# A change to a kernel

A Trainium2 kernel in raw Bass. Each change is traced through the code before it is run; then its result is given, and at the end why.

## The inputs

The reference program's inputs, by name, type and shape:

~~~text
L0_attn_x: float32 [32, 512, 256]
L0_attn_W_in: float32 [1024, 256]
L0_attn_conv_w: float32 [512, 1, 4]
L0_attn_conv_b: float32 [512]
L0_attn_W_x: float32 [129, 512]
L0_attn_A_log: float32 [64]
L0_attn_D: float32 [512]
L0_attn_W_out: float32 [256, 512]
L0_ffn_gate_w: float32 [256, 8]
L0_ffn_gate_b: float32 [8]
L0_ffn_expert_w: float32 [8, 256, 256]
L0_ffn_expert_b: float32 [8, 256]
~~~

## The kernel

This version passes the check below. Parts that the changes do not touch are left out, as marked.

~~~python
from contextlib import ExitStack
import numpy as np
import concourse.bass as bass
from concourse import mybir
P = 128
F32 = mybir.dt.float32
F32R = mybir.dt.float32r
BF16 = mybir.dt.bfloat16
I32 = mybir.dt.int32
U8 = mybir.dt.uint8
ALU = mybir.AluOpType
ACT = mybir.ActivationFunctionType
AX = mybir.AxisListType
EPS = 1e-5
L = 512
DM = 256
DI = 512
DS = 64
DC = 4
E = 8
KB = L // P
QB = 2 * KB
KD = DM // P
CD = DI // P
LEVELS = 7
MAPS = LEVELS + 2
XS_W = DM + 1
NO_TOKEN = 1 << 20
PROJ = 2 * KD + 4 * CD
STAGE_B, STAGE_C = 21, 12
STAGE = STAGE_B + STAGE_C
B_LOGIT, B_BC, B_CT, B_LGT, B_BT, B_EXP, B_RANK = 0, 2, 5, 6, 7, 8, 20
C_TRA, C_XA, C_XB, C_TRB = 21, 25, 27, 29
LEV = 2 * LEVELS
YOUT = 2 * CD + 4
SOFTPLUS = 14
ROUTE = 10
KX = 4
TILE_RING = 8
TURN_AHEAD = 3
UNITS = [(0, 0, 0), (0, 0, 1), (0, 1, 1), (0, 1, 0), (0, 2, 0), (0, 2, 1), (0, 3, 1), (0, 3, 0),
         (1, 0, 0), (1, 0, 1), (1, 1, 1), (1, 1, 0), (1, 2, 0), (1, 2, 1), (1, 3, 0), (1, 3, 1)]
LAG = 2
X_UNIT = [UNITS.index((v // CD, v % CD, 0)) for v in range(2 * CD)]
OF_KIND = [sum(1 for w in UNITS[:u + 1] if w[2] == UNITS[u][2]) for u in range(4 * CD)]
TURNS = 2 * KD
DONE = TURNS + 2 * CD
def shape_constants():
    t = np.arange(P)
    smap = np.zeros((P, MAPS, P), np.float32)
    mask = np.zeros((P, LEVELS, P // 2), np.float32)
    src, dst = t[:, None], t[None, :]
    for l in range(LEVELS):
        h = 1 << l
# ... lines 55 to 63 left out
    code = np.tile(E - np.arange(E, dtype=np.float32), QB)
    reset = np.tile((np.arange(QB) > 0).astype(np.float32), E)
    return smap.reshape(P, -1), mask.reshape(P, -1), ident, upper, code, reset
class Pair:
    def __init__(self, i, off):
        self.i, self.off, self.par = i, off, off % 2
    def plus(self, d):
        return Pair(self.i, self.off + d)
    def count(self, per, k):
        return self.i * (2 * per) + (self.off * per + k)
    def visits(self, per, k=0):
        return self.i * per + (self.off // 2 * per + k)
def after(eng, sem, value):
    if not isinstance(value, int) or value > 0:
        eng.wait_ge(sem, value)
def pass_waits(eng, sem):
    eng.sem_inc(sem, 1)
class Chain:
    def __init__(self, eng, sem, pair, per):
        self.eng, self.sem, self.pair, self.per, self.k = eng, sem, pair, per, 0
    def did(self, ins):
        ins.then_inc(self.sem, 1)
        self.k += 1
    def last(self):
        after(self.eng, self.sem, self.pair.count(self.per, self.k))
def mamba_moe(nc, x, w_in, w_x, w_out, conv, a_row, gate_w, gate_b, ew, eb, smap, mask, ident_d, upper_d,
              rows_d, out):
    T = x.shape[0]
    NPAIR = T // (P * QB)
    CAP = T + P
    DUMMY = E * CAP
    NR = DUMMY + P
    NT = T // P + E
    assert NPAIR % 2 == 0 and NPAIR >= 6 and NT % TILE_RING == 0
    xs_dram = nc.dram_tensor("xs_dram", [NR, XS_W], F32, kind="Internal").ap()
    rs_dram = nc.dram_tensor("rs_dram", [NR, DM], F32, kind="Internal").ap()
    x_pair = x.rearrange("(n q p) d -> n p q d", p=P, q=QB)
    with ExitStack() as ctx:
        def sb(name, shape, dt=F32):
            return ctx.enter_context(nc.sbuf_tensor(name, shape, dt))
        def sb_two(name, shape, other, other_shape):
            at = nc.sbuf_base
            return sb(name, shape), nc.alloc_sbuf_tensor_at(other, other_shape, F32R, offset=at)
        def sem(name):
            return ctx.enter_context(nc.semaphore(name))
        def banks(name):
            return [ctx.enter_context(nc.psum_tensor(f"{name}{i}", [P, 512], F32)) for i in range(2)]
        xn = [sb(f"xn{i}", [P, QB, XS_W]) for i in range(2)]
        stats = sb("stats", [P, QB, 6])
        mv = sb("mv", [P, QB, 2])
# ... lines 114 to 135 left out
        res = sb("res", [P, QB, DM])
# ... lines 137 to 158 left out
        ident = sb("ident", [P, P])
        rows = sb("rows", [P, rows_d.shape[1]])
        upper = sb("upper", [P, P], BF16)
        ones = sb("ones", [P, P], BF16)
# ... lines 163 to 170 left out
        tile_no = rows[:, 152:152 + NT]
        pad_row = rows[:, 152 + NT:160 + NT]
        gm_flat, fac_flat = (v[:, :, :].rearrange("p a n -> p (a n)") for v in (gm, fac))
        w_stage = gm_flat[:, 0:KD * 2 * DI].rearrange("p (k n) -> p k n", k=KD)
        g_stage = gm_flat[:, KD * 2 * DI:KD * (2 * DI + E)].rearrange("p (k n) -> p k n", k=KD)
        wo_stage = gm_flat[:, KD * (2 * DI + E):KD * (2 * DI + E) + CD * DM].rearrange("p (c n) -> p c n", c=CD)
        up_stage, smap_stage = fac_flat[:, 0:P], fac_flat[:, P:P + MAPS * P]
        mask_stage = fac_flat[:, 2 * P + MAPS * P:2 * P + MAPS * P + LEVELS * P // 2]
        small_loaded, win_loaded, large_loaded, win_split, large_ready, pool_consts = map(
            sem, ("small_loaded", "win_loaded", "large_loaded", "win_split", "large_ready", "pool_consts"))
        x_loaded = [sem(f"x_loaded{i}") for i in range(2)]
        xs_sent = [sem(f"xs_sent{i}") for i in range(2)]
        rs_sent = [sem(f"rs_sent{i}") for i in range(2)]
        res_loaded = sem("res_loaded")
        ln_stats, ln_mv, var_ready, rstd_ready, xn_ready = map(
            sem, ("ln_stats", "ln_mv", "var_ready", "rstd_ready", "xn_ready"))
        proj_full, proj_done, hi_ready = map(sem, ("proj_full", "proj_done", "hi_ready"))
        tap_ready, conv_step, z_done, xc_ready = map(sem, ("tap_ready", "conv_step", "z_done", "xc_ready"))
        stage_full, stage_copied = map(sem, ("stage_full", "stage_copied"))
        level_full, level_done, gm_cleared = map(sem, ("level_full", "level_done", "gm_cleared"))
        yout_full, yout_done, gated = map(sem, ("yout_full", "yout_done", "gated"))
        softplus_step, exp_ready, dta_ready, split_ready = map(
            sem, ("softplus_step", "exp_ready", "dta_ready", "split_ready"))
        bdt_ready, bdtc_ready, diag_ready, kq_ready, kx_step = map(
            sem, ("bdt_ready", "bdtc_ready", "diag_ready", "kq_ready", "kx_step"))
        route_step, counted, pos_ready = map(sem, ("route_step", "counted", "pos_ready"))
        free_early = gz[0][:, :, :, :].rearrange("p a b n -> p (a b n)")
        free_late = xc[1][:, :, :, :].rearrange("p a b n -> p (a b n)")
        ew_sb = xc[0][:, :, :, :].rearrange("p a b n -> p (a b n)")
        eb_sb = free_early[:, 0:E * DM]
        tmp = [free_early[:, E * DM + r * NT:E * DM + (r + 1) * NT] for r in range(7)]
        zero = free_early[:, E * DM + 7 * NT:E * DM + 7 * NT + XS_W]
        xs_t = [xn[0][:, r, :] for r in range(TILE_RING)]
        rs_t = [free_late[:, r * DM:(r + 1) * DM] for r in range(TILE_RING)]
        xt_t = [free_late[:, (TILE_RING + r) * DM:(TILE_RING + r + 1) * DM] for r in range(4)]
        prod = yout_bank + level_bank
        turned = proj_bank + stage_bank
        tok_i = [pos[0][:, r:r + 1] for r in range(TILE_RING)]
        signal = sb("signal", [1, 8])
        pad_i = sb("pad_i", [P, E], I32)
        tile_i = sb("tile_i", [1, 3 * NT], I32)
        cnt_i = sb("cnt_i", [P, E], I32)
        table_step, table_ready, pads_ready, pads_sent = map(
            sem, ("table_step", "table_ready", "pads_ready", "pads_sent"))
        ew_loaded = sem("ew_loaded")
        wout_split, y_gated, y_high = map(sem, ("wout_split", "y_gated", "y_high"))
        dve_passed, pool_passed = map(sem, ("dve_passed", "pool_passed"))
        a_exp = sem("a_exp")
        xs_got = [sem(f"xs_got{r}") for r in range(TILE_RING)]
        rs_got = [sem(f"rs_got{r}") for r in range(TILE_RING)]
        out_sent = [sem(f"out_sent{r}") for r in range(TILE_RING)]
        t_turned, t_copied, t_product, t_biased, t_tok, t_sum = map(
            sem, ("t_turned", "t_copied", "t_product", "t_biased", "t_tok", "t_sum"))
        def of_tiles(engine, first, most):
            return nc.values_load_multi_w_load_instructions(tile_i[0:1, bass.ds(first, TILE_RING)], engines=[engine],
                                                            min_val=0, max_val=most)[1]
        def of_tile(engine, at, most):
            return nc.values_load_multi_w_load_instructions(tile_i[0:1, at:at + 1], engines=[engine],
                                                            min_val=0, max_val=most)[1][0]
        block = ctx.enter_context(nc.Block())
        def blk(ap, ab, j):
            return ap[:, :, ab, j * P:(j + 1) * P]
        @block.sync
        def _(sp_eng):
            sp_eng.dma_start(xn[0][:, :, 0:DM], x_pair[0]).then_inc(x_loaded[0], 16)
            small = [(ident[:, :], ident_d), (rows[:, :], rows_d), (a_neg[:, :], a_row), (gb[:, :], gate_b),
                     (convs[:, :, :], conv.rearrange("(c p) n -> p c n", p=P)),
                     (g_stage, gate_w.rearrange("(k p) n -> p k n", p=P))]
            for dst, src in small:
                sp_eng.dma_start(dst, src).then_inc(small_loaded, 16)
            sp_eng.dma_start(w_stage, w_in.rearrange("(k p) n -> p k n", p=P)).then_inc(win_loaded, 16)
            large = [(wx[:, :, :], w_x.rearrange("(c p) n -> p c n", p=P)),
                     (wo_stage, w_out.rearrange("(c p) n -> p c n", p=P)),
                     (up_stage, upper_d), (smap_stage, smap), (mask_stage, mask)]
            for dst, src in large:
                sp_eng.dma_start(dst, src).then_inc(large_loaded, 16)
            sp_eng.dma_start(xn[1][:, :, 0:DM], x_pair[1]).then_inc(x_loaded[1], 16)
            sp_eng.dma_start(res[:, :, :], x_pair[0]).then_inc(res_loaded, 16)
            def pair_loads(n):
                nxt = n.plus(2)
                after(sp_eng, xs_sent[n.par], n.visits(16 * QB, 16 * QB))
                sp_eng.dma_start(xn[n.par][:, :, 0:DM], x_pair[nxt.i * 2 + nxt.off]).then_inc(x_loaded[n.par], 16)
                after(sp_eng, rs_sent[n.par], n.visits(16 * QB, 16 * QB))
                sp_eng.dma_start(res[:, :, :], x_pair[n.i * 2 + n.off + 1]).then_inc(res_loaded, 16)
            with sp_eng.Fori(0, NPAIR // 2 - 1) as i:
                pair_loads(Pair(i, 0))
                pair_loads(Pair(i, 1))
            after(sp_eng, rs_sent[0], 16 * QB * (NPAIR // 2))
            sp_eng.dma_start(res[:, :, :], x_pair[NPAIR - 1]).then_inc(res_loaded, 16)
            sp_eng.wait_ge(yout_done, YOUT * (NPAIR - 1))
            sp_eng.dma_start(ew_sb.rearrange("p (e k n) -> p e k n", e=E, k=KD),
                             ew.rearrange("e (k p) n -> p e k n", p=P)).then_inc(ew_loaded, 16)
            sp_eng.dma_start(eb_sb, eb).then_inc(ew_loaded, 16)
            for par in range(2):
                sp_eng.wait_ge(xs_sent[par], 16 * QB * (NPAIR // 2))
            sp_eng.wait_ge(pads_sent, 32 * (E + 1))
            sp_eng.wait_ge(table_ready, 1)
            def load_xs(row, r):
                sp_eng.dma_start(xs_t[r], xs_dram[bass.ds(row, P), :]).then_inc(xs_got[r], 16)
            def load_rs(row, r):
                sp_eng.dma_start(rs_t[r], rs_dram[bass.ds(row, P), :]).then_inc(rs_got[r], 16)
            row = of_tiles(mybir.EngineType.SP, 0, NR - P)
            for r in range(TILE_RING):
                load_xs(row[r], r)
            for par in range(2):
                sp_eng.wait_ge(rs_sent[par], 16 * QB * (NPAIR // 2))
            for r in range(TILE_RING):
                load_rs(row[r], r)
            with sp_eng.Fori(0, NT // TILE_RING - 1) as i:
                row = of_tiles(mybir.EngineType.SP, i * TILE_RING + TILE_RING, NR - P)
                for r in range(TILE_RING):
                    sp_eng.wait_ge(out_sent[r], i * 16 + 16)
                    load_xs(row[r], r)
                    load_rs(row[r], r)
        @block.tensor
        def _(pe):
            class Use:
                def __init__(self, banks, full, done):
                    self.banks, self.full, self.done = banks, full, done
                def begin(self, pair, per, k):
                    after(pe, self.done, pair.count(per, k - 1))
                    return self.banks[(pair.off * per + k) % 2]
            def proj_begin(m, k):
                at, w = (k - 2, m) if k >= 2 else (k - 2 + PROJ, m.plus(-1))
                u = at - TURNS
                if u >= 0 and UNITS[u][2]:
                    after(pe, z_done, w.count(2 * CD, OF_KIND[u]))
                else:
                    after(pe, proj_done, w.count(DONE, TURNS + OF_KIND[u] if u >= 0 else at + 1))
                return proj_bank[k % 2]
            stage = Use(stage_bank, stage_full, stage_copied)
            level = Use(level_bank, level_full, level_done)
            yout = Use(yout_bank, yout_full, yout_done)
            def turn_x(m, ab, k):
                u = ab * KD + k
# ... lines 306 to 344 left out
            def turn_states(m, u, src):
                ps = stage.begin(m, STAGE, u)
                for j in range(KB):
                    ins = pe.transpose(ps[:, j * P:(j + 1) * P], src[:, 2 * j:2 * j + 2, :], ident[:, :])
                ins.then_inc(stage_full, 1)
# ... lines 350 to 420 left out
            def step(n, do_ab, do_cd):
                m = n.plus(1)
                if do_ab:
                    turn_x(m, 0, 0), turn_x(m, 0, 1)
                if do_cd:
                    for j in range(KB):
                        turn_xc(n, 0, j)
                if do_ab:
                    turn_x(m, 1, 0), turn_x(m, 1, 1)
                for u in range(8):
                    if do_cd and u < LEVELS:
                        score(n, 0, u)
                    if do_ab:
                        project(m, u)
                if do_cd:
                    cross(n, 0), cross(n, 1)
                for u in range(8):
                    if do_ab:
                        project(m, 8 + u)
                    if do_cd and u < LEVELS:
                        score(n, 1, u)
                    if do_cd and u % 2:
                        product_y(n, 0, u // 2)
                if do_cd:
                    for j in range(KB):
                        turn_xc(n, 1, j)
                if do_ab:
                    logits(m, 0), logits(m, 1)
                if do_cd:
                    product_y(n, 1, 0), product_y(n, 1, 1)
                if do_ab:
                    for g in range(3):
                        token_products(m, g)
                if do_cd:
                    product_y(n, 1, 2), product_y(n, 1, 3)
                if do_ab:
                    after(pe, stage_copied, m.count(STAGE, B_BC + 3))
                    turn_states(m, B_CT, bc[:, 1, :, :])
                    turn_logits(m)
                    after(pe, bdt_ready, m.count(1, 1))
                    turn_states(m, B_BT, bdt)
                for e in range(12):
                    if do_ab:
                        exponents(m, e)
                    if do_cd and e % 4 == 3:
                        product_out(n, e // 4)
                if do_ab:
                    rank(m)
                if do_cd:
                    product_out(n, 3)
# ... lines 471 to 481 left out
            def turn_tile(t):
                pe.wait_ge(xs_got[t % TILE_RING], t // TILE_RING * 16 + 16)
                ps, x_t = turned[t % 4], xs_t[t % TILE_RING]
                pe.transpose(ps[:, 0:P], x_t[:, 0:P], ident[:, :])
                pe.transpose(ps[:, P:2 * P], x_t[:, P:2 * P], ident[:, :]).then_inc(t_turned, 1)
            def tile_column(t):
                return of_tile(mybir.EngineType.PE, NT + t, (E - 1) * KD * DM)
            col = [tile_column(t) for t in range(TILE_RING)]
            pe.wait_ge(stage_copied, STAGE * NPAIR)
            for t in range(TURN_AHEAD):
                turn_tile(t)
            for t in range(NT):
                if t + TURN_AHEAD < NT:
                    turn_tile(t + TURN_AHEAD)
                pe.wait_ge(t_copied, t + 1)
                pe.wait_ge(t_sum, t + 1)
                for k in range(KD):
                    ins = pe.matmul(prod[t % 4][:, 0:DM], xt_t[t % 4][:, k * P:(k + 1) * P],
                                    ew_sb[:, bass.ds(col[t % TILE_RING] + k * DM, DM)], start=(k == 0), stop=(k == KD - 1))
                ins.then_inc(t_product, 1)
                if t + TILE_RING < NT:
                    col[t % TILE_RING] = tile_column(t + TILE_RING)
        @block.scalar
        def _(act):
            def staged(pair, k, out_ap, in_ap, fn=ACT.Copy, **kw):
                after(act, stage_full, pair.count(STAGE, k + 1))
                act.activation(out_ap, in_ap, fn, **kw).then_inc(stage_copied, 1)
            def bank(pair, k):
                return stage_bank[(pair.off * STAGE + k) % 2]
            def high_part(m, u):
                after(act, proj_full, m.count(PROJ, u + 1))
                act.activation(xt_hi[:, u % KD, u // KD, :], proj_bank[u % 2][:, :], ACT.Copy).then_inc(hi_ready, 1)
# ... lines 514 to 523 left out
            def silu_x(m, v):
                after(act, proj_done, m.count(DONE, TURNS + OF_KIND[X_UNIT[v]]))
                part = xc[m.par][:, v % CD, v // CD, :]
                act.activation(part, part, ACT.Silu).then_inc(xc_ready, 1)
            def units(m, us):
                for u in us:
                    unit(m, u)
                    for v in range(2 * CD):
                        if X_UNIT[v] == u - LAG:
                            silu_x(m, v)
            def gated_high(n, ab, c):
                after(act, y_gated, n.count(2 * CD, ab * CD + c + 1))
                act.activation(gy_hi[n.par][:, c, ab, :], gz[n.par][:, c, ab, :], ACT.Copy).then_inc(y_high, 1)
# ... lines 537 to 544 left out
            def step(n, do_ab, do_cd):
                m = n.plus(1)
                if do_ab:
                    high_part(m, 0), high_part(m, 1)
                if do_cd:
                    for j in range(KB):
                        staged(n, C_TRA + j, xct[:, j, :], bank(n, C_TRA + j)[:, :])
                if do_ab:
                    high_part(m, 2), high_part(m, 3)
                    units(m, range(8))
                if do_cd:
                    cross_copy(n, 0), cross_copy(n, 1)
                if do_ab:
                    units(m, range(8, 11))
                for c in range(CD):
                    if do_cd and c < CD - 1:
                        gated_high(n, 0, c)
                    if do_ab:
                        units(m, range(11 + 2 * c, min(13 + 2 * c, 16)))
                if do_ab:
                    for v in range(2 * CD):
                        if X_UNIT[v] > 15 - LAG:
                            silu_x(m, v)
                if do_cd:
                    for j in range(KB):
                        staged(n, C_TRB + j, xct[:, j, :], bank(n, C_TRB + j)[:, :])
                if do_ab:
                    w = 2 * DS + 1
                    after(act, bdtc_ready, m.plus(-1).count(1, 1))
                    for ab in range(2):
                        staged(m, B_LOGIT + ab, lgt[:, ab, :], bank(m, B_LOGIT + ab)[0:E, :], ACT.Identity, bias=gb[:, :])
                if do_cd:
                    gated_high(n, 0, CD - 1)
                if do_ab:
                    for g in range(3):
                        nq = min(3, QB - 3 * g)
                        after(act, stage_full, m.count(STAGE, B_BC + g + 1))
                        ps = bank(m, B_BC + g)[:, 0:nq * w].rearrange("p (q n) -> p q n", n=w)
                        for t in range(2):
                            act.activation(bc[:, t, 3 * g:3 * g + nq, :], ps[:, :, t * DS:(t + 1) * DS], ACT.Copy)
                        act.activation(raw_dt[:, 3 * g:3 * g + nq], ps[:, :, 2 * DS], ACT.Copy).then_inc(stage_copied, 1)
                    after(act, softplus_step, m.count(SOFTPLUS, 1))
                    act.activation(sp[1][:, :], sp[0][:, :], ACT.Exp).then_inc(exp_ready, 1)
                if do_cd:
                    gated_high(n, 1, 0), gated_high(n, 1, 1)
                if do_ab:
                    after(act, kx_step, m.plus(-1).count(KX, KX))
                    staged(m, B_CT, ct[:, :], bank(m, B_CT)[:, :])
                    staged(m, B_LGT, lg[:, :, :], bank(m, B_LGT)[:, 0:QB * E].rearrange("p (q e) -> p q e", e=E))
                    staged(m, B_BT, bt[:, :], bank(m, B_BT)[:, :])
                t = MAPS // 3
                for e in range(12):
                    if do_cd and e in (1, 4):
                        gated_high(n, 1, 2 + e // 4)
                    if do_ab:
                        third, j = e // KB, e % KB
                        staged(m, B_EXP + e, fac[:, third * t:(third + 1) * t, j * P:(j + 1) * P],
                               bank(m, B_EXP + e)[:, 0:t * P].rearrange("p (t n) -> p t n", n=P), ACT.Exp)
                if do_ab:
                    staged(m, B_RANK, rk[:, :], bank(m, B_RANK)[:, 0:2 * E])
# ... lines 605 to 615 left out
            step(Pair(0, NPAIR - 1), False, True)
            act.wait_ge(yout_full, YOUT * NPAIR)
            with act.Fori(0, NT // TILE_RING) as i:
                for r in range(TILE_RING):
                    act.wait_ge(t_turned, i * TILE_RING + (r + 1))
                    act.activation(xt_t[r % 4], turned[r % 4][:, 0:DM], ACT.Copy).then_inc(t_copied, 1)
        @block.vector
        def _(dve):
            def ln_stats_of(l):
# ... lines 625 to 628 left out
                after(dve, ln_stats, l.count(1, 1))
                pass_waits(dve, dve_passed)
                for q in range(QB):
                    ins = dve.bn_aggr(mv[:, q, :], stats[:, q, :])
                ins.then_inc(ln_mv, 1)
            def ln_apply(l, first=False):
                after(dve, rstd_ready, l.count(1, 1))
                if first:
# ... lines 637 to 643 left out
            def low_part(m, u):
                after(dve, hi_ready, m.count(2 * KD, u + 1))
                dve.tensor_tensor(xt_lo[:, u % KD, u // KD, :], proj_bank[u % 2][:, :],
                                  xt_hi[:, u % KD, u // KD, :].bitcast(F32), ALU.subtract).then_inc(proj_done, 1)
# ... lines 648 to 657 left out
            def project(m, u):
                ab, c, isz = UNITS[u]
                if not isz:
                    conv(m, u)
# ... lines 662 to 669 left out
            def mask_level(n, ab, l):
# ... lines 671 to 676 left out
                dve.wait_ge(large_ready, 1)
                pass_waits(dve, dve_passed)
                h, g, w = 1 << l, P // 2 >> l, P // 2
                right = gm[:, ab, :].rearrange("p (j g t h) -> p j g t h", j=KB, t=2, h=h)[:, :, 0:g, 1, :]
# ... lines 681 to 684 left out
            def gate_y(n, ab, c):
# ... lines 686 to 691 left out
                dve.scalar_tensor_tensor(y, y, convs[:, c, DC + 1:DC + 2], yout_bank[u % 2][:, :], ALU.mult,
                                         ALU.add).then_inc(yout_done, 1)
                after(dve, yout_done, n.count(YOUT, u + 1))
                dve.tensor_tensor(g, g, y, ALU.mult).then_inc(y_gated, 1)
            def gated_low(n, ab, c):
                after(dve, y_high, n.count(2 * CD, ab * CD + c + 1))
                g = gz[n.par][:, c, ab, :]
                dve.tensor_tensor(gy_lo[n.par][:, c, ab, :], g, gy_hi[n.par][:, c, ab, :].bitcast(F32), ALU.subtract).then_inc(gated, 1)
            def add_residual(n, o):
# ... lines 701 to 704 left out
                dve.tensor_tensor(r, yout_bank[o % 2][:, :].rearrange("p (q d) -> p q d", q=2), r,
                                  ALU.add).then_inc(yout_done, 1)
            raw = raw_dt[:, :]
            def softplus_start(m):
# ... lines 709 to 740 left out
            def route_count(m):
# ... lines 742 to 755 left out
                ch.did(dve.tensor_tensor_scan(cs[:, :, :].rearrange("p e q -> p (e q)"), reset,
                                              oh[:, :, :].rearrange("p e q -> p (e q)"), 0.0, ALU.mult, ALU.add))
                ch.last()
                dve.tensor_copy(rt[:, :], cs[:, :, QB - 1]).then_inc(counted, 1)
                return ch
            def route_place(m, ch):
                after(dve, stage_copied, m.count(STAGE, B_RANK + 1))
                after(dve, pos_ready, m.count(1, 0))
                ch.did(dve.tensor_tensor(b1[:, :], base[:, :], rk[:, 0:E], ALU.add))
                ch.last()
                ch.did(dve.tensor_tensor(cs[:, :, :], cs[:, :, :], b1[:, :].unsqueeze(2).to_broadcast([P, E, QB]), ALU.add))
                ch.last()
                ch.did(dve.tensor_tensor(cs[:, :, :], cs[:, :, :], oh[:, :, :], ALU.mult))
                ch.last()
                ch.did(dve.tensor_reduce(posf[:, :], cs[:, :, :].rearrange("p e q -> p q e"), AX.X, ALU.add))
                assert ch.k == ROUTE
                dve.tensor_tensor(base[:, :], base[:, :], rk[:, E:2 * E], ALU.add)
                ch.last()
                after(dve, xs_sent[m.par], m.visits(16 * QB))
                after(dve, rs_sent[m.par], m.visits(16 * QB))
                dve.tensor_copy(pos[m.par][:, :], posf[:, :]).then_inc(pos_ready, 1)
            def scale_level(m, l):
                h = 1 << l
                after(dve, stage_copied, m.count(STAGE, B_EXP + (l // (MAPS // 3) + 1) * KB))
                f, b, c = (v.rearrange("p (g t h) -> p g t h", t=2, h=h) for v in (fac[:, l, :], bt[:, :], ct[:, :]))
                dve.tensor_tensor(f[:, :, 0, :], f[:, :, 0, :], b[:, :, 0, :], ALU.mult)
                dve.tensor_tensor(f[:, :, 1, :], f[:, :, 1, :], c[:, :, 1, :], ALU.mult).then_inc(kq_ready, 1)
            def scale_between(m):
                suf, pre = fac[:, LEVELS, :], fac[:, LEVELS + 1, :]
# ... lines 785 to 789 left out
                dve.tensor_copy(kx[:, 0:P], pre[:, 2 * P:3 * P])
                dve.tensor_scalar(kx[:, P:2 * P], pre[:, 3 * P:4 * P], tot[:, 1:2], None, ALU.mult)
                dve.tensor_scalar(pre[:, 0:P], suf[:, 0:P], tot[:, 0:1], None, ALU.mult).then_inc(kx_step, 1)
            def sum_diag(m):
                after(dve, bdtc_ready, m.count(1, 1))
                dve.tensor_reduce(diag[:, :], dta[:, :, :], AX.X, ALU.add).then_inc(diag_ready, 1)
            def step(n, do_ab, do_cd, do_ln):
                m, l = n.plus(1), n.plus(2)
                if do_ab:
                    low_part(m, 0), low_part(m, 1)
                if do_cd:
                    clear_gm(n, 0)
                if do_ab:
                    low_part(m, 2), low_part(m, 3)
                for u in range(8):
                    if do_cd and u < LEVELS:
                        mask_level(n, 0, u)
                    if do_ab:
                        project(m, u)
                if do_cd:
                    clear_gm(n, 1)
                for u in range(8):
                    if do_ab:
                        project(m, 8 + u)
                    if do_cd and u < LEVELS:
                        mask_level(n, 1, u)
                    if do_cd and u % 2:
                        gate_y(n, 0, u // 2)
                        if u > 1:
                            gated_low(n, 0, u // 2 - 1)
                if do_ln:
                    ln_stats_of(l)
                if do_cd:
                    gate_y(n, 1, 0), gate_y(n, 1, 1)
                    gated_low(n, 0, 3)
                if do_ab:
                    ch = softplus_start(m)
                    softplus_end(m, ch)
                if do_cd:
                    gate_y(n, 1, 2)
                    gated_low(n, 1, 0), gated_low(n, 1, 1)
                if do_ab:
                    ch = route_count(m)
                if do_cd:
                    gate_y(n, 1, 3)
                    gated_low(n, 1, 2)
                if do_ab:
                    sum_diag(m)
                    for lv in range(3):
                        scale_level(m, lv)
                if do_cd:
                    add_residual(n, 0)
                    gated_low(n, 1, 3)
                if do_ab:
                    for lv in range(3, 6):
                        scale_level(m, lv)
                if do_ln:
                    ln_apply(l, first=do_ln == "first")
                if do_cd:
                    add_residual(n, 1)
                if do_ab:
                    scale_level(m, 6)
                    scale_between(m)
                    route_place(m, ch)
                if do_cd:
                    add_residual(n, 2), add_residual(n, 3)
# ... lines 856 to 864 left out
            dve.wait_ge(a_exp, 1)
            dve.tensor_scalar(a_neg[:, :], a_neg[:, :], -1.0, None, ALU.mult).then_inc(table_step, 1)
            dve.wait_ge(table_step, 3)
            ln_apply(Pair(0, 0), first=True)
            dve.wait_ge(win_split, 1)
            dve.tensor_tensor(win_lo[:, :, :], w_stage, win_hi[:, :, :].bitcast(F32), ALU.subtract).then_inc(win_split, 1)
            step(Pair(0, -1), True, False, "first")
            dve.wait_ge(large_ready, 1)
            dve.tensor_copy(wout_hi[:, :, :], wo_stage).then_inc(wout_split, 1)
            dve.wait_ge(wout_split, 1)
            dve.tensor_tensor(wout_lo[:, :, :], wo_stage, wout_hi[:, :, :].bitcast(F32), ALU.subtract).then_inc(wout_split, 1)
            step(Pair(0, 0), True, True, True)
            with dve.Fori(0, NPAIR // 2 - 2) as i:
                step(Pair(i, 1), True, True, True)
                step(Pair(i, 2), True, True, True)
            step(Pair(0, NPAIR - 3), True, True, True)
            step(Pair(0, NPAIR - 2), True, True, False)
            ch = Chain(dve, table_step, Pair(0, 0), 0)
            ch.k = 3
            ones_row, cnt, ntf, end = tmp[0][:, 0:E], tmp[0][:, E:2 * E], tmp[0][:, 2 * E:3 * E], tmp[0][:, 3 * E:4 * E]
            dve.wait_ge(pos_ready, NPAIR)
            dve.wait_ge(yout_full, YOUT * (NPAIR - 1))
            ch.did(dve.memset(zero[:, 0:DM], 0.0))
            ch.did(dve.memset(zero[:, DM:XS_W], float(NO_TOKEN)))
            ch.did(dve.memset(ones_row, 1.0))
            ch.did(dve.tensor_tensor(cnt, base[:, :], base0, ALU.subtract))
            ch.last()
            dve.tensor_tensor(pad_i[:, :], base[:, :], pad_row, ALU.add).then_inc(pads_ready, 1)
            ch.did(dve.tensor_scalar(cnt_i[:, :], cnt, float(P - 1), None, ALU.add))
            ch.last()
            ch.did(dve.tensor_scalar(cnt_i[:, :], cnt_i[:, :], 7, None, ALU.arith_shift_right))
            ch.last()
            ch.did(dve.tensor_copy(ntf, cnt_i[:, :]))
            ch.last()
            ch.did(dve.tensor_tensor_scan(end, ones_row, ntf, 0.0, ALU.mult, ALU.add))
            ch.last()
            e_j, first, t3 = tmp[1], tmp[2], tmp[3]
            ch.did(dve.memset(e_j, 0.0))
            ch.did(dve.memset(first, 0.0))
            for e in range(E):
                ch.last()
                ch.did(dve.scalar_tensor_tensor(e_j, tile_no, end[:, e:e + 1], e_j, ALU.is_ge, ALU.add))
                ch.did(dve.tensor_scalar(t3, tile_no, end[:, e:e + 1], ntf[:, e:e + 1], ALU.is_ge, ALU.mult))
                ch.last()
                ch.did(dve.tensor_tensor(first, first, t3, ALU.add))
            ch.last()
            ch.did(dve.tensor_tensor(t3, tile_no, first, ALU.subtract))
            ch.did(dve.tensor_scalar(tmp[4], e_j, float(CAP), None, ALU.mult))
            ch.did(dve.tensor_scalar(tmp[5], e_j, float(E - 1), float(KD * DM), ALU.min, ALU.mult))
            ch.did(dve.tensor_scalar(tmp[6], e_j, float(E - 1), float(DM), ALU.min, ALU.mult))
            ch.last()
            ch.did(dve.scalar_tensor_tensor(t3, t3, float(P), tmp[4], ALU.mult, ALU.add))
            ch.last()
            ch.did(dve.tensor_scalar(tile_i[0:1, 0:NT], t3[0:1, :], float(DUMMY), None, ALU.min))
            ch.did(dve.tensor_copy(tile_i[0:1, NT:2 * NT], tmp[5][0:1, :]))
            ch.did(dve.tensor_copy(tile_i[0:1, 2 * NT:3 * NT], tmp[6][0:1, :]))
            ch.last()
            dve.memset(signal[:, 0:1], 0.0).then_inc(table_ready, 1)
            step(Pair(0, NPAIR - 1), False, True, False)
            for b in range(4):
                dve.memset(signal[:, 2 + b:3 + b], 0.0).then_inc(t_sum, 1)
            dve.wait_ge(table_ready, 1)
            def tile_bias(t):
                return of_tile(mybir.EngineType.DVE, 2 * NT + t, (E - 1) * DM)
            col = [tile_bias(t) for t in range(TILE_RING)]
            dve.wait_ge(ew_loaded, 32)
            for t in range(NT):
                r, got = t % TILE_RING, t // TILE_RING * 16 + 16
                dve.wait_ge(xs_got[r], got)
                dve.tensor_copy(tok_i[r], xs_t[r][:, DM:XS_W]).then_inc(t_tok, 1)
                dve.wait_ge(rs_got[r], got)
                dve.tensor_tensor(rs_t[r], rs_t[r], eb_sb[:, bass.ds(col[r], DM)], ALU.add).then_inc(t_biased, 1)
                if t + TILE_RING < NT:
                    col[r] = tile_bias(t + TILE_RING)
                dve.wait_ge(t_biased, t + 1)
                dve.wait_ge(t_product, t + 1)
                dve.tensor_tensor(rs_t[r], prod[t % 4][:, 0:DM], rs_t[r], ALU.add).then_inc(t_sum, 1)
        @block.gpsimd
        def _(pool):
            def rstd_of(l):
                after(pool, ln_mv, l.count(1, 1))
                pass_waits(pool, pool_passed)
                pool.tensor_scalar(var_eps[:, :], mv[:, :, 1], EPS, None, ALU.add).then_inc(var_ready, 1)
                after(pool, var_ready, l.count(1, 1))
                pool.tensor_tensor(rstd[:, :], var_eps[:, :], neg_half[:, :], ALU.pow).then_inc(rstd_ready, 1)
            def state_products(m):
                after(pool, softplus_step, m.count(SOFTPLUS, SOFTPLUS))
                pool.tensor_tensor(bdt[:, :, :], bc[:, 0, :, :], sp[4][:, :].unsqueeze(2).to_broadcast([P, QB, DS]),
                                   ALU.mult).then_inc(bdt_ready, 1)
                after(pool, split_ready, m.count(2, 2))
                after(pool, bdt_ready, m.count(1, 1))
                pool.tensor_tensor(dta[:, :, :], bdt[:, :, :], bc[:, 1, :, :], ALU.mult).then_inc(bdtc_ready, 1)
            def scatter(dst, rows_sb, pair, sent, blocks=range(QB)):
                for q in blocks:
                    pool.indirect_dma_start(dst, bass.IndirectOffsetOnAxis(ap=pos[pair.par][:, q:q + 1], axis=0),
                                            rows_sb[:, q, :], None).then_inc(sent, 16)
            def step(n, do_ab, do_cd, do_ln, before=True):
                m, l = n.plus(1), n.plus(2)
                if before:
                    after(pool, yout_done, n.plus(-1).count(YOUT, YOUT))
                    pass_waits(pool, pool_passed)
                for v in range(2 * CD):
                    if before:
                        scatter(rs_dram[:, :], res, n.plus(-1), rs_sent[1 - n.par], [v])
                if do_ln:
                    rstd_of(l)
                if do_ab:
                    state_products(m)
                    after(pool, pos_ready, m.count(1, 1))
                    pass_waits(pool, pool_passed)
                    scatter(xs_dram[:, :], xn[m.par], m, xs_sent[m.par])
            pool.memset(neg_half[:, :], -0.5).then_inc(pool_consts, 1)
            pool.memset(ones[:, :], 1.0).then_inc(pool_consts, 1)
            pool.wait_ge(pool_consts, 2)
            rstd_of(Pair(0, 0))
            pool.wait_ge(large_loaded, 16 * 5)
            pool.tensor_copy(upper[:, :], up_stage)
            pool.tensor_copy(smap_r[:, :], smap_stage)
            pool.tensor_copy(masks[:, :], mask_stage).then_inc(large_ready, 1)
            step(Pair(0, -1), True, False, True, False)
            step(Pair(0, 0), True, True, True, False)
            with pool.Fori(0, NPAIR // 2 - 2) as i:
                step(Pair(i, 1), True, True, True)
                step(Pair(i, 2), True, True, True)
            step(Pair(0, NPAIR - 3), True, True, True)
            step(Pair(0, NPAIR - 2), True, True, False)
            step(Pair(0, NPAIR - 1), False, True, False)
            pool.wait_ge(pads_ready, 1)
            for dst, w in ((xs_dram, XS_W), (rs_dram, DM)):
                for e in range(E):
                    pool.indirect_dma_start(dst[:, :], bass.IndirectOffsetOnAxis(ap=pad_i[:, e:e + 1], axis=0),
                                            zero[:, 0:w], None).then_inc(pads_sent, 16)
                pool.dma_start(dst[DUMMY:NR, :], zero[:, 0:w]).then_inc(pads_sent, 16)
            for o in range(QB // 2):
                pool.wait_ge(yout_done, YOUT * (NPAIR - 1) + 2 * CD + o + 1)
                scatter(rs_dram[:, :], res, Pair(0, NPAIR - 1), rs_sent[1], [2 * o, 2 * o + 1])
            with pool.Fori(0, NT // TILE_RING) as i:
                for r in range(TILE_RING):
                    pool.wait_ge(t_tok, i * TILE_RING + (r + 1))
                    pool.wait_ge(t_sum, i * TILE_RING + (r + 5))
                    pass_waits(pool, pool_passed)
                    pool.indirect_dma_start(out[:, :], bass.IndirectOffsetOnAxis(ap=tok_i[r], axis=0), rs_t[r], None,
                                            bounds_check=T - 1, oob_is_err=False).then_inc(out_sent[r], 16)
            for r in range(TILE_RING):
                pool.wait_ge(out_sent[r], 16 * (NT // TILE_RING))
def kernel(L0_attn_x, L0_attn_W_in, L0_attn_conv_w, L0_attn_conv_b, L0_attn_W_x, L0_attn_A_log, L0_attn_D, L0_attn_W_out,
           L0_ffn_gate_w, L0_ffn_gate_b, L0_ffn_expert_w, L0_ffn_expert_b):
    import concourse.bacc as bacc
    from concourse.bass_utils import run_bass_kernel_spmd
    x = np.ascontiguousarray(L0_attn_x).reshape(-1, DM)
    T = x.shape[0]
    smap, mask, ident, upper, code, reset = shape_constants()
    p = np.arange(P, dtype=np.float32)[:, None]
    q = np.arange(QB, dtype=np.float32)[None, :]
    e = np.arange(E, dtype=np.float32)[None, :]
    full = lambda v: np.broadcast_to(v, (P, v.shape[-1]))
    rows = np.concatenate([full(code[None]), full(reset[None]), full(e * (T + P) - 1), q * P + p, q * P + p + QB * P,
                           full(np.arange(T // P + E, dtype=np.float32)[None]), full(0 * e) + p + 1], 1).astype(np.float32)
    conv = np.concatenate([np.asarray(L0_attn_conv_w)[:, 0, :], np.asarray(L0_attn_conv_b)[:, None],
                           np.asarray(L0_attn_D)[:, None]], 1)
    arrays = {
        "x": x,
        "w_in": np.asarray(L0_attn_W_in).T,
        "w_x": np.asarray(L0_attn_W_x).T,
        "w_out": np.asarray(L0_attn_W_out).T,
        "conv": conv,
        "a_row": np.broadcast_to(np.asarray(L0_attn_A_log)[None], (P, DS)),
        "gate_w": np.asarray(L0_ffn_gate_w),
        "gate_b": np.asarray(L0_ffn_gate_b)[:, None],
        "ew": np.asarray(L0_ffn_expert_w),
        "eb": np.broadcast_to(np.asarray(L0_ffn_expert_b).reshape(1, -1), (P, E * DM)),
        "smap": smap, "mask": mask, "ident_d": ident, "upper_d": upper, "rows_d": rows,
    }
    nc = bacc.Bacc("TRN2", target_bir_lowering=False, num_devices=1)
    args, feed = {}, {}
    for name, a in arrays.items():
        a = np.ascontiguousarray(a)
        feed[f"in_{name}"] = a
        args[name] = nc.dram_tensor(f"in_{name}", a.shape, mybir.dt.from_np(a.dtype), kind="ExternalInput").ap()
    out = nc.dram_tensor("out_x", [T, DM], F32, kind="ExternalOutput").ap()
    mamba_moe(nc, out=out, **args)
    r = run_bass_kernel_spmd(nc, [feed], core_ids=[0])
    return r.results[0]["out_x"].reshape(L0_attn_x.shape)
~~~

## The check

Each version is built for the chip and then run in the instruction-level simulator with its race detector on. The run must end, and the outputs must be finite and agree with the reference within bounds. A version can fail by a data race, a semaphore race, a deadlock, NaN or inf, wrong values, a read of memory that it has not written, or a refusal by the build. The simulator fills memory that was never written with NaN and refuses most reads of bytes that still belong to an earlier tile. The race detector takes semaphore waits and drains, with what follows from them, as order. Queue order serves between TensorE's matmuls and transposes, except in the row-tile case below; on another engine it does not order a compute instruction's write after an earlier compute instruction's read, whatever the distance. It also counts as data races, when nothing orders them, two engines on one PSUM bank and 32-partition quadrant, reads included; two matmuls from different row tiles of one tiling mode into one bank and quadrant; and two Pool instructions in which different Q7 cores both read or both write the same 16 partitions, the cores being counted from each operand's start partition. A wait on an engine's compute instruction covers its earlier compute instructions. Most reads of SBUF or PSUM bytes last written under another tensor's name are refused, padding included.

## Change 1, to the kernel above

~~~diff
--- before.py
+++ after.py
@@ -25,7 +25,6 @@
 LEVELS = 7
 MAPS = LEVELS + 2
 XS_W = DM + 1
-NO_TOKEN = 1 << 20
 PROJ = 2 * KD + 4 * CD
 STAGE_B, STAGE_C = 21, 12
 STAGE = STAGE_B + STAGE_C
@@ -96,8 +95,8 @@
     NT = T // P + E
     assert NPAIR % 2 == 0 and NPAIR >= 6 and NT % TILE_RING == 0
     xs_dram = nc.dram_tensor("xs_dram", [NR, XS_W], F32, kind="Internal").ap()
-    rs_dram = nc.dram_tensor("rs_dram", [NR, DM], F32, kind="Internal").ap()
     x_pair = x.rearrange("(n q p) d -> n p q d", p=P, q=QB)
+    out_pair = out[0:T, :].rearrange("(n q p) d -> n p q d", p=P, q=QB)
     with ExitStack() as ctx:
         def sb(name, shape, dt=F32):
             return ctx.enter_context(nc.sbuf_tensor(name, shape, dt))
@@ -180,7 +179,7 @@
             sem, ("small_loaded", "win_loaded", "large_loaded", "win_split", "large_ready", "pool_consts"))
         x_loaded = [sem(f"x_loaded{i}") for i in range(2)]
         xs_sent = [sem(f"xs_sent{i}") for i in range(2)]
-        rs_sent = [sem(f"rs_sent{i}") for i in range(2)]
+        res_sent = sem("res_sent")
         res_loaded = sem("res_loaded")
         ln_stats, ln_mv, var_ready, rstd_ready, xn_ready = map(
             sem, ("ln_stats", "ln_mv", "var_ready", "rstd_ready", "xn_ready"))
@@ -201,7 +200,7 @@
         tmp = [free_early[:, E * DM + r * NT:E * DM + (r + 1) * NT] for r in range(7)]
         zero = free_early[:, E * DM + 7 * NT:E * DM + 7 * NT + XS_W]
         xs_t = [xn[0][:, r, :] for r in range(TILE_RING)]
-        rs_t = [free_late[:, r * DM:(r + 1) * DM] for r in range(TILE_RING)]
+        y_t = [free_late[:, r * DM:(r + 1) * DM] for r in range(TILE_RING)]
         xt_t = [free_late[:, (TILE_RING + r) * DM:(TILE_RING + r + 1) * DM] for r in range(4)]
         prod = yout_bank + level_bank
         turned = proj_bank + stage_bank
@@ -217,10 +216,8 @@
         dve_passed, pool_passed = map(sem, ("dve_passed", "pool_passed"))
         a_exp = sem("a_exp")
         xs_got = [sem(f"xs_got{r}") for r in range(TILE_RING)]
-        rs_got = [sem(f"rs_got{r}") for r in range(TILE_RING)]
         out_sent = [sem(f"out_sent{r}") for r in range(TILE_RING)]
-        t_turned, t_copied, t_product, t_biased, t_tok, t_sum = map(
-            sem, ("t_turned", "t_copied", "t_product", "t_biased", "t_tok", "t_sum"))
+        t_turned, t_copied, t_product, t_tok, t_sum = map(sem, ("t_turned", "t_copied", "t_product", "t_tok", "t_sum"))
         def of_tiles(engine, first, most):
             return nc.values_load_multi_w_load_instructions(tile_i[0:1, bass.ds(first, TILE_RING)], engines=[engine],
                                                             min_val=0, max_val=most)[1]
@@ -250,38 +247,39 @@
                 nxt = n.plus(2)
                 after(sp_eng, xs_sent[n.par], n.visits(16 * QB, 16 * QB))
                 sp_eng.dma_start(xn[n.par][:, :, 0:DM], x_pair[nxt.i * 2 + nxt.off]).then_inc(x_loaded[n.par], 16)
-                after(sp_eng, rs_sent[n.par], n.visits(16 * QB, 16 * QB))
+                after(sp_eng, yout_done, n.count(YOUT, YOUT))
+                sp_eng.dma_start(out_pair[n.i * 2 + n.off], res[:, :, :]).then_inc(res_sent, 16)
+                after(sp_eng, res_sent, n.count(16, 16))
                 sp_eng.dma_start(res[:, :, :], x_pair[n.i * 2 + n.off + 1]).then_inc(res_loaded, 16)
             with sp_eng.Fori(0, NPAIR // 2 - 1) as i:
                 pair_loads(Pair(i, 0))
                 pair_loads(Pair(i, 1))
-            after(sp_eng, rs_sent[0], 16 * QB * (NPAIR // 2))
+            sp_eng.wait_ge(yout_done, YOUT * (NPAIR - 1))
+            sp_eng.dma_start(out_pair[NPAIR - 2], res[:, :, :]).then_inc(res_sent, 16)
+            sp_eng.wait_ge(res_sent, 16 * (NPAIR - 1))
             sp_eng.dma_start(res[:, :, :], x_pair[NPAIR - 1]).then_inc(res_loaded, 16)
-            sp_eng.wait_ge(yout_done, YOUT * (NPAIR - 1))
             sp_eng.dma_start(ew_sb.rearrange("p (e k n) -> p e k n", e=E, k=KD),
                              ew.rearrange("e (k p) n -> p e k n", p=P)).then_inc(ew_loaded, 16)
             sp_eng.dma_start(eb_sb, eb).then_inc(ew_loaded, 16)
             for par in range(2):
                 sp_eng.wait_ge(xs_sent[par], 16 * QB * (NPAIR // 2))
-            sp_eng.wait_ge(pads_sent, 32 * (E + 1))
+            sp_eng.wait_ge(pads_sent, 16 * (E + 1))
             sp_eng.wait_ge(table_ready, 1)
             def load_xs(row, r):
                 sp_eng.dma_start(xs_t[r], xs_dram[bass.ds(row, P), :]).then_inc(xs_got[r], 16)
-            def load_rs(row, r):
-                sp_eng.dma_start(rs_t[r], rs_dram[bass.ds(row, P), :]).then_inc(rs_got[r], 16)
             row = of_tiles(mybir.EngineType.SP, 0, NR - P)
             for r in range(TILE_RING):
                 load_xs(row[r], r)
-            for par in range(2):
-                sp_eng.wait_ge(rs_sent[par], 16 * QB * (NPAIR // 2))
-            for r in range(TILE_RING):
-                load_rs(row[r], r)
+            for o in range(QB // 2):
+                sp_eng.wait_ge(yout_done, YOUT * (NPAIR - 1) + 2 * CD + o + 1)
+                sp_eng.dma_start(out_pair[NPAIR - 1][:, 2 * o:2 * o + 2, :],
+                                 res[:, 2 * o:2 * o + 2, :]).then_inc(res_sent, 16)
             with sp_eng.Fori(0, NT // TILE_RING - 1) as i:
                 row = of_tiles(mybir.EngineType.SP, i * TILE_RING + TILE_RING, NR - P)
                 for r in range(TILE_RING):
-                    sp_eng.wait_ge(out_sent[r], i * 16 + 16)
+                    sp_eng.wait_ge(t_turned, i * TILE_RING + (r + 1))
+                    sp_eng.wait_ge(t_tok, i * TILE_RING + (r + 1))
                     load_xs(row[r], r)
-                    load_rs(row[r], r)
         @block.tensor
         def _(pe):
             class Use:
@@ -772,7 +770,6 @@
                 dve.tensor_tensor(base[:, :], base[:, :], rk[:, E:2 * E], ALU.add)
                 ch.last()
                 after(dve, xs_sent[m.par], m.visits(16 * QB))
-                after(dve, rs_sent[m.par], m.visits(16 * QB))
                 dve.tensor_copy(pos[m.par][:, :], posf[:, :]).then_inc(pos_ready, 1)
             def scale_level(m, l):
                 h = 1 << l
@@ -885,7 +882,7 @@
             dve.wait_ge(pos_ready, NPAIR)
             dve.wait_ge(yout_full, YOUT * (NPAIR - 1))
             ch.did(dve.memset(zero[:, 0:DM], 0.0))
-            ch.did(dve.memset(zero[:, DM:XS_W], float(NO_TOKEN)))
+            ch.did(dve.tensor_scalar(zero[:, DM:XS_W], pad_row[:, 0:1], float(T - 1), None, ALU.add))
             ch.did(dve.memset(ones_row, 1.0))
             ch.did(dve.tensor_tensor(cnt, base[:, :], base0, ALU.subtract))
             ch.last()
@@ -929,16 +926,15 @@
             col = [tile_bias(t) for t in range(TILE_RING)]
             dve.wait_ge(ew_loaded, 32)
             for t in range(NT):
-                r, got = t % TILE_RING, t // TILE_RING * 16 + 16
-                dve.wait_ge(xs_got[r], got)
+                r, turn = t % TILE_RING, t // TILE_RING
+                dve.wait_ge(xs_got[r], turn * 16 + 16)
+                if turn:
+                    dve.wait_ge(out_sent[r], turn * 16)
                 dve.tensor_copy(tok_i[r], xs_t[r][:, DM:XS_W]).then_inc(t_tok, 1)
-                dve.wait_ge(rs_got[r], got)
-                dve.tensor_tensor(rs_t[r], rs_t[r], eb_sb[:, bass.ds(col[r], DM)], ALU.add).then_inc(t_biased, 1)
+                dve.wait_ge(t_product, t + 1)
+                dve.tensor_tensor(y_t[r], prod[t % 4][:, 0:DM], eb_sb[:, bass.ds(col[r], DM)], ALU.add).then_inc(t_sum, 1)
                 if t + TILE_RING < NT:
                     col[r] = tile_bias(t + TILE_RING)
-                dve.wait_ge(t_biased, t + 1)
-                dve.wait_ge(t_product, t + 1)
-                dve.tensor_tensor(rs_t[r], prod[t % 4][:, 0:DM], rs_t[r], ALU.add).then_inc(t_sum, 1)
         @block.gpsimd
         def _(pool):
             def rstd_of(l):
@@ -954,18 +950,12 @@
                 after(pool, split_ready, m.count(2, 2))
                 after(pool, bdt_ready, m.count(1, 1))
                 pool.tensor_tensor(dta[:, :, :], bdt[:, :, :], bc[:, 1, :, :], ALU.mult).then_inc(bdtc_ready, 1)
-            def scatter(dst, rows_sb, pair, sent, blocks=range(QB)):
-                for q in blocks:
+            def scatter(dst, rows_sb, pair, sent):
+                for q in range(QB):
                     pool.indirect_dma_start(dst, bass.IndirectOffsetOnAxis(ap=pos[pair.par][:, q:q + 1], axis=0),
                                             rows_sb[:, q, :], None).then_inc(sent, 16)
-            def step(n, do_ab, do_cd, do_ln, before=True):
+            def step(n, do_ab, do_ln):
                 m, l = n.plus(1), n.plus(2)
-                if before:
-                    after(pool, yout_done, n.plus(-1).count(YOUT, YOUT))
-                    pass_waits(pool, pool_passed)
-                for v in range(2 * CD):
-                    if before:
-                        scatter(rs_dram[:, :], res, n.plus(-1), rs_sent[1 - n.par], [v])
                 if do_ln:
                     rstd_of(l)
                 if do_ab:
@@ -981,30 +971,26 @@
             pool.tensor_copy(upper[:, :], up_stage)
             pool.tensor_copy(smap_r[:, :], smap_stage)
             pool.tensor_copy(masks[:, :], mask_stage).then_inc(large_ready, 1)
-            step(Pair(0, -1), True, False, True, False)
-            step(Pair(0, 0), True, True, True, False)
+            step(Pair(0, -1), True, True)
+            step(Pair(0, 0), True, True)
             with pool.Fori(0, NPAIR // 2 - 2) as i:
-                step(Pair(i, 1), True, True, True)
-                step(Pair(i, 2), True, True, True)
-            step(Pair(0, NPAIR - 3), True, True, True)
-            step(Pair(0, NPAIR - 2), True, True, False)
-            step(Pair(0, NPAIR - 1), False, True, False)
+                step(Pair(i, 1), True, True)
+                step(Pair(i, 2), True, True)
+            step(Pair(0, NPAIR - 3), True, True)
+            step(Pair(0, NPAIR - 2), True, False)
             pool.wait_ge(pads_ready, 1)
-            for dst, w in ((xs_dram, XS_W), (rs_dram, DM)):
-                for e in range(E):
-                    pool.indirect_dma_start(dst[:, :], bass.IndirectOffsetOnAxis(ap=pad_i[:, e:e + 1], axis=0),
-                                            zero[:, 0:w], None).then_inc(pads_sent, 16)
-                pool.dma_start(dst[DUMMY:NR, :], zero[:, 0:w]).then_inc(pads_sent, 16)
-            for o in range(QB // 2):
-                pool.wait_ge(yout_done, YOUT * (NPAIR - 1) + 2 * CD + o + 1)
-                scatter(rs_dram[:, :], res, Pair(0, NPAIR - 1), rs_sent[1], [2 * o, 2 * o + 1])
+            for e in range(E):
+                pool.indirect_dma_start(xs_dram[:, :], bass.IndirectOffsetOnAxis(ap=pad_i[:, e:e + 1], axis=0),
+                                        zero[:, :], None).then_inc(pads_sent, 16)
+            pool.dma_start(xs_dram[DUMMY:NR, :], zero[:, :]).then_inc(pads_sent, 16)
+            pool.wait_ge(res_sent, 16 * (NPAIR - 1 + QB // 2))
             with pool.Fori(0, NT // TILE_RING) as i:
                 for r in range(TILE_RING):
                     pool.wait_ge(t_tok, i * TILE_RING + (r + 1))
                     pool.wait_ge(t_sum, i * TILE_RING + (r + 5))
                     pass_waits(pool, pool_passed)
-                    pool.indirect_dma_start(out[:, :], bass.IndirectOffsetOnAxis(ap=tok_i[r], axis=0), rs_t[r], None,
-                                            bounds_check=T - 1, oob_is_err=False).then_inc(out_sent[r], 16)
+                    pool.indirect_dma_start(out[:, :], bass.IndirectOffsetOnAxis(ap=tok_i[r], axis=0), y_t[r], None,
+                                            compute_op=ALU.add).then_inc(out_sent[r], 16)
             for r in range(TILE_RING):
                 pool.wait_ge(out_sent[r], 16 * (NT // TILE_RING))
 def kernel(L0_attn_x, L0_attn_W_in, L0_attn_conv_w, L0_attn_conv_b, L0_attn_W_x, L0_attn_A_log, L0_attn_D, L0_attn_W_out,
@@ -1041,7 +1027,7 @@
         a = np.ascontiguousarray(a)
         feed[f"in_{name}"] = a
         args[name] = nc.dram_tensor(f"in_{name}", a.shape, mybir.dt.from_np(a.dtype), kind="ExternalInput").ap()
-    out = nc.dram_tensor("out_x", [T, DM], F32, kind="ExternalOutput").ap()
+    out = nc.dram_tensor("out_x", [T + P, DM], F32, kind="ExternalOutput").ap()
     mamba_moe(nc, out=out, **args)
     r = run_bass_kernel_spmd(nc, [feed], core_ids=[0])
-    return r.results[0]["out_x"].reshape(L0_attn_x.shape)
+    return r.results[0]["out_x"][:T].reshape(L0_attn_x.shape)
~~~

### Trace

1. Hunks in order.
- `NO_TOKEN` and `rs_dram` go; `out_pair` views rows 0..T-1 of `out`.
- `rs_sent[2]` becomes the single `res_sent`; `rs_t` becomes `y_t` on the same columns of `free_late`; `rs_got` and `t_biased` go.
- SP stores `res` straight to `out_pair`, then reloads `res`; `pads_sent` drops to 16*(E+1); the last pair is stored in four parts; the `xs_t` reload waits on `t_turned` and `t_tok`.
- DVE: `route_place` loses an `rs_sent` wait; the pad token becomes T+p; the tile loop waits on `out_sent` and adds PSUM and bias into `y_t`.
- Pool: residual scatters and their `yout_done` waits go; one pad target is left; a wait on all of `res_sent`; the final scatter gains `compute_op=ALU.add` and loses its bounds check.
- `out_x` has T+P rows and the host returns `[:T]`.

2. Does `res` stay intact until stored? `pair_loads(n)` waits `yout_done >= 12(n+1)`, issues the store, waits `res_sent >= 16(n+1)`, and only then loads. For n=0 these are 12 and 16; for n=1, 24 and 32. The loop ends at n=NPAIR-3. The tail waits 12(NPAIR-1), stores pair NPAIR-2, waits 16(NPAIR-1) and loads the last block. One store is in flight at a time, so each full count means landed data. `gate_y` and `add_residual` are partly left out; eight plus four printed increments give YOUT=12.

3. Last pair: SP waits `YOUT*(NPAIR-1)+8+o+1` for o=0..3 and stores slices 2o..2o+1, the two blocks of one `add_residual`. `res_sent` totals 16*(NPAIR-1+4), exactly the Pool wait before its loop. Every plain store to `out` therefore lands before any accumulate. No earlier waiter on `res_sent` remains that these four could satisfy early.

4. Can the new SP wait block the chain? DVE `step(n)` needs x for n+2, issued first in `pair_loads(n)`, after `yout_done` of n-1. DVE finished step n-1 earlier, and Pool sends xs of pair n in its step n-1. At the end SP waits pads and table, both produced before DVE's last step; Pool waits `res_sent` only after issuing pads. No cycle appears.

5. Which orders went with Pool's removed `yout_done` wait? `bdt` and `dta` are rewritten for m. `state_products(m)` waits `softplus_step`, whose DVE chain needs ACT's `exp_ready`. ACT before that waits `bdtc_ready` of m-1 and has copied B_BT of m-1 out of PSUM, after PE's transposes of `bdt`. The old Pool reads are closed by the same `bdtc_ready` wait. The DVE read in `sum_diag` precedes the softplus increments. `var_eps` is covered by `rstd_ready`, then DVE's next `ln_mv`.

6. `pos[par]` had two readers, the xs and residual scatters. Only xs scatters remain, and `after(dve, xs_sent[m.par], m.visits(16 * QB))` still holds the rewrite. `tok_i` on `pos[0]` is first written after `xs_got`, whose loads SP issues after both full `xs_sent` waits.

7. `y_t`: tile 0 writes `xc[1]` columns after `t_product >= 1`. PE's product waited `t_sum >= 1`, from a DVE memset after the last pair's DVE work, and `t_copied`, from ACT. So old DVE, PE and ACT accesses are ordered. At tile 8, r=0, DVE waits `out_sent[0] >= 16` before both `tok_i[0]` and `y_t[0]` are overwritten. One PSUM and one SBUF fp32 input is legal for VectorE.

8. `xs_t`: in trip i, slot r is reloaded after `t_turned` and `t_tok` reach 8i+r+1, so PE and DVE are done reading it. Trip 0 slot 0 needs 1, trip 1 slot 0 needs 9. PE turns only three tiles ahead, so tile 8 can wait for tile 0. Reuse of the `prod` banks is closed by `t_sum >= t+1`, which with four initial increments means tile t-4.

9. Pad tokens: `pad_row` is p+1, so `pad_row[:, 0:1] + (T-1)` is T+p, exact in fp32. Within one indirect DMA the destinations are distinct. The DUMMY block also gets T..T+127. `zero[:, :]` spans the XS_W columns, both written before `pads_ready` through `ch.last()`.

10. Are destinations distinct between DMAs? Formerly pads carried 1<<20 and were dropped by `bounds_check=T - 1`. Now every partly filled expert tile accumulates into a run of rows of T..T+127, and every dummy tile into all 128. NT is T/128+8, and eight rounded-up counts sum to at most T/128+7, so at least one dummy tile always exists, and other tiles normally carry pads.

11. What orders two such DMAs? Pool waits `t_tok` and `t_sum` for its own tile, raises `pool_passed` and issues; there is no wait on the previous tile's `out_sent`. DVE's `dve.wait_ge(out_sent[r], turn * 16)` reaches back eight tiles, so tiles t and t+1 may be in flight together. Take two adjacent tiles with pads: both read and write overlapping rows of `out[T:T+P]`. The Trainium skill's DMA page says nothing holds an accumulating DMA's bytes between its read and write, and calls for a wait on the earlier semaphore; one queue gives no such order. This is an unordered DRAM read-modify-write pair. Slicing to `[:T]` hides its values, not the access.

12. Real tokens: `pos` gives each token one row, so rows below T get one add after the landed residual. No duplicate arises there.

13. Who first writes `out[T:T+P]`? `out_pair` stops at T and no memset covers the rest. The first pad accumulate therefore reads rows no instruction has written: a second fault, depending on how the output buffer starts out. The NaN stays outside the returned rows.

14. Weighing: SP's residual path, the rings and the removed Pool waits close. What remains sits in the pad rows: overlapping unordered accumulates and a read of unwritten rows. The unwritten read is met by the earliest pad tile if the accumulate's read counts as one; the overlap depends on no starting contents and follows from the printed waits. The forecast is a data race on the pad rows, with some chance that accumulates on rows nobody uses go unreported.

Verdict before the run: it fails with a data race (chance of passing: 38 in 100).

### Result

The version failed with a data race.

~~~text
RaceCondition: Single-core race (core 0)
READ(out_x) without proper synchronization with prior op WRITE(out_x) that updates out_sent4 to 256, but this READ only waited on out_sent4 >= 240. Both are SDMA packets (numbered per (queue, engine) ring, over the whole run, in the order their producers registered them): prior is packet #261 on SWDGE queue 0 (qPoolDynamic) engine 12; current is packet #268 on SWDGE queue 0 (qPoolDynamic) engine 14: different SDMA engines of one queue, and nothing but a waited semaphore orders packets across engines. Remedy: wait the earlier DMA's semaphore before issuing the later one, or keep every packet of [cut]
Prior Instruction I-14220 :  PL DMACopy out=[dt.float32@out_x_set:[[256, 16512], [1, 256]]] in=[dt.float32@xc1_set+1024:[[4096, 128], [1, 256]], dt.int32@pos0_set+4:[[8, 128], [1, 1]], R[Pool_last_index_14218]] queue=qPoolDynamic mode=Copy oob_is_err=True cce_op=AluOpType.add single_packet=False ant_dge_precooked=False  update:S[out_sent4]+=16
Current Instruction I-14212 :  PL DMACopy out=[dt.float32@out_x_set:[[256, 16512], [1, 256]]] in=[dt.float32@xc1_set+768:[[4096, 128], [1, 256]], dt.int32@pos0_set+3:[[8, 128], [1, 1]], R[Pool_last_index_14210]] queue=qPoolDynamic mode=Copy oob_is_err=True cce_op=AluOpType.add single_packet=False ant_dge_precooked=False  update:S[out_sent3]+=16
~~~

## Trying a fix

Steps 10 and 11 found it. With T = 16384, `out_sent4` reaching 256 is tile 124's write, the current read tile 131's; that tile's DVE wait covers `out_sent[3]` only. The remedy is cut. Restoring the bounds check drops the pad rows, which also removes step 13's unwritten read.

~~~diff
--- before.py
+++ after.py
@@ -991,4 +991,5 @@
                     pass_waits(pool, pool_passed)
                     pool.indirect_dma_start(out[:, :], bass.IndirectOffsetOnAxis(ap=tok_i[r], axis=0), y_t[r], None,
+                                            bounds_check=T - 1, oob_is_err=False,
                                             compute_op=ALU.add).then_inc(out_sent[r], 16)
             for r in range(TILE_RING):
~~~

Pad tokens are T..T+127, all above T-1, so no accumulate touches the shared or unwritten rows. Real tokens stay distinct, and their residuals have landed before Pool's loop. Dropped rows must still complete `out_sent`, as they did before the change. The new risk is the pairing of a bounds check with `compute_op`, or a detector that counts dropped rows because T+p now lies inside `out_x`. Both look less likely than a pass. Chance of passing: 84 in 100.

The patched version passed the check.

The run confirms that with out-of-range rows dropped the accumulates carry no race, and that `bounds_check` works with `compute_op` in the simulator; the patched version was not run on a chip. It is a cure: no pad row reaches `out`, and no wait is added. It gives up the change's accumulation of pads into spare rows. Those P rows of `out_x` and the slice `[:T]` now serve nothing and could go.

## Why change 1 failed

Two accumulating DMAs that name one row need to be ordered by a waited semaphore or an explicit drain; the message itself says that nothing but a waited semaphore orders packets across engines. Before the change, token `1 << 20` and the bounds check kept pads out of `out`, and real tokens have one row each. On a chip (not run) the Trainium skill's DMA page says such additions can be lost, but `[:T]` cuts the shared rows off: the returned rows would be unharmed.

The trace in hindsight. Step 11 decided it: no wait on a neighbouring tile's `out_sent`, and a reach of eight tiles. Its adjacent pair was an example; the reported pair is seven tiles apart. Pad tiles eight or more apart are ordered by that wait, which fits a report so late in the loop. Step 13's unwritten rows `out[T:T+P]` were not what the run reported, although an earlier pad tile had already been issued there, so neither its second fault nor its NaN was shown; the patched version still allocates those rows but leaves them untouched. Step 14's doubt whether races on discarded rows are reported is settled: they are. Steps 2 and 5 rest partly on left-out lines, in `gate_y`, `add_residual` and the softplus functions.

To carry over. When a scatter becomes an accumulating DMA and dropped pad indices become real rows, check that any two DMAs naming the same row are ordered by a waited semaphore, even if the host discards that row.
